# A change to a kernel

A Trainium2 kernel in raw Bass. Each change is traced through the code before it is run; then its result is given, and at the end why.

## The kernel

This version passes the check below. Parts that the changes do not touch are left out, as marked.

~~~python
import concourse.bass as bass
from concourse import mybir
from contextlib import ExitStack, contextmanager
import numpy as np
P=128
F32=mybir.dt.float32; F16=mybir.dt.float16; BF16=mybir.dt.bfloat16; U32=mybir.dt.uint32
ALU = mybir.AluOpType
ACT = mybir.ActivationFunctionType
X_AX=mybir.AxisListType.X
NB,T,D,NH=8,512,256,256
C=16
I=128; NE=16; NX=NE+1
HEADS,DH,PM=16,64,4
PAIRS=HEADS//2
KV=T+PM
INNER_=HEADS*DH
MASKED=-1e30
RANK=8
H0,K0=16,4
LH,LMK,TAPS,PINV=8,64,33,6
LI=LH*DH; LP=LH//2; GROUP=T//LMK; EDGES=32768; ECH=EDGES//P; EGRP=4; WIN=P+TAPS-1
CPG=EGRP*P
NGRP=EDGES//CPG
PRE=4
# ... lines 25 to 36 left out
def make_ident(nc, ident):
    with ExitStack() as ctx:
        s=ctx.enter_context(semaphores(nc,"ident_"))("step")
        with nc.Block() as blk:
            @blk.gpsimd
            def _(pool):
                nc.gpsimd.memset(ident[:,:],0.0).then_inc(s,1)
# ... lines 44 to 56 stand in the diff
            ctx.enter_context(nc.allow_non_contiguous_dma(reason="a few small vectors"))
# ... lines 58 to 67 stand in the diff
            nc.gpsimd.memset(ones[:,:],1.0).then_inc(const,1)
# ... lines 69 to 118 stand in the diff
            const,dv,ac,st,conv_in,line_out,taps_in,zeroed=[sem1(n) for n in "const,dv,ac,st,conv_in,line_out,taps_in,zeroed".split(",")]
            block=c1.enter_context(nc.Block())
            @block.gpsimd
            def _(pool):
                nc.gpsimd.memset(line[:,:],0.0).then_inc(zeroed,1)
                nc.gpsimd.memset(one[:,:],1.0).then_inc(const,1)
                nc.gpsimd.memset(qbd[:,:,:,:],0.0).then_inc(const,1)
                nc.gpsimd.memset(klbd[:,:,:],0.0).then_inc(const,1)
                nc.gpsimd.memset(bd[:,:],0.0).then_inc(const,1)
                nc.gpsimd.memset(A2b[:,:,:],0.0).then_inc(const,1)
                pool.wait_ge(const,5)
                for h in range(2): nc.gpsimd.memset(bd[h*DH:(h+1)*DH,h*DH:(h+1)*DH],1.0).then_inc(const,1)
            @block.sync
            def _(sp):
                sp.wait_ge(zeroed,1)
                sp.dma_start(line[:,P-1:P-1+TAPS],conv).then_inc(conv_in,16)
                sp.wait_ge(conv_in,16)
                sp.dma_start(taps_dram,line[:,:].rearrange("h (a l) -> h a l",a=1).broadcast_to([LH,P,P-1+WIN])).then_inc(line_out,16)
                sp.wait_ge(line_out,16)
                L=P-1+WIN
                sp.dma_start(taps[:,:,:],bass.AP(taps_dram.tensor,P-1,[[L-1,P],[P*L,LH],[1,WIN]])).then_inc(taps_in,16)
                sp.wait_ge(taps_in,16)
            @block.vector
            def _(dve):
# ... lines 143 to 150 stand in the diff
                step(i)
                dve.wait_ge(st,4)
                step(nc.vector.tensor_copy(kT[:,:,:],B[:,:,:]))
                def soft(ps,dst,w,done):
                    r=lambda a: a.rearrange("p j (b m) -> p j b m",m=LMK)
                    for j in range(LP): i=nc.vector.tensor_reduce(out=mx[:,w,j],in_=ps[:,j].rearrange("p (b m) -> p b m",m=LMK),axis=X_AX,op=ALU.max)
                    step(i)
                    for j in range(LP): i=nc.vector.tensor_tensor(dst[:,j].rearrange("p (b m) -> p b m",m=LMK),ps[:,j].rearrange("p (b m) -> p b m",m=LMK),mx[:,w,j:j+1].rearrange("p a b -> p b a").broadcast_to([P,8,LMK]),ALU.subtract)
                    step(i)
                    dve.wait_ge(ac,done)
# ... lines 161 to 172 left out
                dve.wait_ge(ac,6)
# ... lines 174 to 190 left out
            def _(act):
                act.wait_ge(const,5); act.wait_ge(st,1)
                for h in range(2):
                    for j in range(LP):
                        i=nc.scalar.activation(qbd[h*DH:(h+1)*DH,j,:,h*DH:(h+1)*DH],A[h*DH:(h+1)*DH,j].rearrange("p (b m) -> p b m",m=LMK),ACT.Copy,scale=DH**-0.5/GROUP)
                i.then_inc(ac,1)
                act.wait_ge(st,3)
# ... lines 198 to 208 stand in the diff
                nc.scalar.activation(A1T[:,:,:],A[:,:,:],ACT.Copy).then_inc(ac,1)
            @block.tensor
            def _(pe):
                def proj(ps,part,src):
# ... lines 213 to 229 stand in the diff
                pe.wait_ge(ac,3)
# ... lines 231 to 253 stand in the diff
            sem2=c2.enter_context(semaphores(nc,"pinv_"))
            xt=sb2("xt",[P,LP,P]); z=sb2("z",[P,LP,P]); zt=sb2("zt",[P,LP,P]); y=sb2("y",[P,LP,P]); r=sb2("r",[P,LP,P]); t1=sb2("t1",[P,LP,P]); t2=sb2("t2",[P,LP,P]); o=sb2("o",[P,LP,T])
            ps=[c2.enter_context(nc.psum_tensor(f"pinv_ps{i}",[P,512],F32)) for i in range(4)]; po=c2.enter_context(nc.psum_tensor("pinv_po",[P,4,512],F32))
            dv,ac,st=[sem2(n) for n in ("dv","ac","st")]
            idl=ident[:,:].rearrange("p (a n) -> p a n",a=1).broadcast_to([P,LP,P])
            f=lambda a: a.rearrange("p j n -> p (j n)")
            g=lambda a: a.rearrange("p (j n) -> p j n",j=LP)
            block=c2.enter_context(nc.Block())
            @block.tensor
            def _(pe):
# ... lines 264 to 271 left out
                pe.wait_ge(dv,3)
                for it in range(PINV):
                    n=3+5*it
                    pe.wait_ge(dv,n); prod(ps[0],xt,z)
                    pe.wait_ge(dv,n+2); prod(ps[1],y,r)
                    pe.wait_ge(dv,n+3)
                    if it: pe.wait_ge(ac,it)
                    prod(ps[2],y,r)
                    pe.wait_ge(dv,n+4)
                    prod(ps[1],zt,r)
                    prod(ps[2],r,zt)
                pe.wait_ge(dv,3+5*PINV); pe.wait_ge(ac,PINV)
# ... lines 284 to 296 left out
            def _(dve):
                c_=[0]
                def step(i):
                    c_[0]+=1; i.then_inc(dv,1); dve.wait_ge(dv,c_[0])
# ... lines 301 to 330 left out
def adjacency_stage(nc, XT, HT, xg, rows_in, cols_in, vals_in, wq_w, wk_w, wv_w, wv_b, cols_dram):
    I32=mybir.dt.int32
    with ExitStack() as ctx:
        sb=lambda n,s,d=F32: ctx.enter_context(nc.sbuf_tensor("adj_"+n,s,d))
        sem=ctx.enter_context(semaphores(nc,"adj_"))
        ones=sb("ones",[P,P]); alpha=sb("alpha",[P,T]); wv=sb("wv",[P,2,D]); bv=sb("bv",[P,2])
        EB=4; en=sb("en",[P,EB,2,T]); enced=sem("enced")
        def at_b(X,b): return X[:,:,b,:]
        with ExitStack() as c1:
            sb1=lambda n,s,d=F32: c1.enter_context(nc.sbuf_tensor("edge_"+n,s,d))
# ... lines 341 to 349 left out
            w_in,cols_i,rows_i,cols_out,const,enc_made,proj,khi,prep,matched,gathered,weighed,high,low,placed,total,products,spread,maxed,exped,alphad,dvp=[sem1(n) for n in "w_in,cols_i,rows_i,cols_out,const,enc_made,proj,khi,prep,matched,gathered,weighed,high,low,placed,total,products,spread,maxed,exped,alphad,dvp".split(",")]
# ... lines 351 to 386 left out
                def step(i):
                    c_[0]+=1; i.then_inc(dvp,1); dve.wait_ge(dvp,c_[0])
# ... lines 389 to 473 left out
        value,xled,sigd,squared,diffed,moved,mixed,doubled=[sem(n) for n in "value,xled,sigd,squared,diffed,moved,mixed,doubled".split(",")]
# ... lines 475 to 525 left out
def lstm_stage(nc, XT, HT, wx, wh, bias, h0T, g, W2, ident, T=T):
    with ExitStack() as ctx:
        sb=lambda n,s,d=F32: ctx.enter_context(nc.sbuf_tensor(n,s,d))
        sem=ctx.enter_context(semaphores(nc,"lstm_"))
# ... lines 530 to 540 left out
        ones=sb("ones_rows",[P,C//2*NB],F16)
# ... lines 542 to 658 left out
        def _(dve):
# ... lines 660 to 690 left out
            for q in range(4):
                for k in range(2):
                    at=(q*2+k)*BR
# ... lines 694 to 696 left out
class Core: pass
def attention_core(nc, XT, HT, c_):
    NP_,BPI,PM,rope=c_.pairs,c_.batch_per_turn,c_.pm,c_.rope
    W_=NP_*P
    S=NP_*BPI
    QT=T//P
# ... lines 703 to 720 left out
    with ExitStack() as ctx:
        sb=lambda n,s,d=F32: ctx.enter_context(nc.sbuf_tensor(c_.name+"_"+n,s,d))
        sem=ctx.enter_context(semaphores(nc,c_.name+"_"))
# ... lines 724 to 726 left out
        QK=sb("QK",[P,4,2,2,PM+T],F16)
# ... lines 728 to 734 left out
        s_ps=ctx.enter_context(nc.psum_tensor(c_.name+"_sp",[P,2,512],F32)); st_ps=ctx.enter_context(nc.psum_tensor(c_.name+"_stp",[P,2,512],F32)); acc=ctx.enter_context(nc.psum_tensor(c_.name+"_acc",[P,2,512],F32))
        mtp=s_ps[:,0,:].bitcast(BF16)
        h_hi,h_ready,cleared,proj,evac,turned,summed,hi,lo,pm_kept=[sem(n) for n in "h_hi,h_ready,cleared,proj,evac,turned,summed,hi,lo,pm_kept".split(",")]
# ... lines 738 to 740 left out
        st_done,exped,p_low,pv_done,inverted,o_ready,o_turned,o_kept=[sem(n) for n in "st_done,exped,p_low,pv_done,inverted,o_ready,o_turned,o_kept".split(",")]
# ... lines 742 to 751 left out
        def _(pe):
            pe.wait_ge(cleared,6)
            def project(it,j):
                n,what=divmod(j,2); m=n%NP_
                pe.wait_ge(evac,it*2*S+j)
                if what==0:
                    pe.wait_ge(added[0],batches_out(it,n-2))
                    if m==0:
                        pe.wait_ge(h_ready,2*(it*BPI+n//NP_)+2)
                        if not rope: pe.wait_ge(c_.w_ready,it*BPI+n//NP_+1)
# ... lines 762 to 765 left out
                last.then_inc(proj,1)
# ... lines 767 to 780 left out
            def scores(it,n,g):
                if g==0:
                    pe.wait_ge(hi,it*2*S+2*n+2)
                    if rope: pe.wait_ge(pm_kept,it*S+n+1)
                    pe.wait_ge(m_copied,it*S+n)
                pe.wait_ge(maxed,it*S*NG+n*NG+g)
                q=QK[:,n%4,0]; k_=QK[:,n%4,1]; at=0
                for qt in GROUPS[g]:
                    w_=min(key_columns(qt),T)
# ... lines 790 to 800 stand in the diff
                pe.sem_inc(pe_passed,1)
                for qt in range(QT): last=nc.tensor.transpose(mtp[:,qt*P:(qt+1)*P],mparts[:,qt,:],c_.identb[:,:])
                last.then_inc(m_turned,1)
            def scores_T(it,n,t):
# ... lines 805 to 809 left out
                for tt in ([t,QT] if rope and t==QT-1 else [t]):
                    q0=first_query(tt); rows=PM if tt==QT else P; at=0 if tt==t else T-first_query(t); w_=T-q0
                    for h in range(2): nc.tensor.matmul(st_ps[0:rows,h,at:at+w_],c_.ones[head(h),0:rows],mT[head(h),q0:T],start=(tt==t),stop=False,skip_group_check=True)
                    for i,(qpart,kpart) in enumerate(((0,0),(1,0),(0,1))):
# ... lines 814 to 820 stand in the diff
                if t==0:
                    pe.wait_ge(o_ready,it*S+n)
                    pe.wait_ge(v_low,it*S+n+1)
                if rope and t==QT-1: pe.wait_ge(tail_in[n%4],16*(it*(S//4)+n//4+1))
                for tt in ([t,QT] if rope and t==QT-1 else [t]):
                    for h in range(2):
                        for a in query_tiles(tt):
                            at=weights_at(tt,a); out=acc[:,h,a*(DH+1):(a+1)*(DH+1)]
                            for p,part,wide in ((PH,0,DH+1),(PH,1,DH),(PL,0,DH+1)):
                                last=nc.tensor.matmul(out[:,0:wide],p[:,h,at:at+P],V[:,n%4,tt,part,h,0:wide],start=(tt==0 and a==0 and p is PH and part==0),stop=(tt==(ROWS-1) and p is PL),skip_group_check=True)
# ... lines 831 to 836 left out
            def outputs(it,n,m,pairs):
# ... lines 838 to 840 left out
                for q in pairs:
# ... lines 842 to 844 left out
                    else: last=nc.tensor.matmul((pj,vo)[m][:,:],c_.wo[:,q,m*P:(m+1)*P],ao[:,q,:],start=(q==0),stop=(q==NP_-1))
                if pairs[-1]==NP_-1: last.then_inc(o_done[m],1)
            def rope_slot(it,s):
# ... lines 848 to 850 left out
                if s>=0 and after_outputs(s+1): project_values(it,s+1)
                if s>=1: values(it,s-1,0); values(it,s-1,1)
                if s>=0: turn_max(it,s)
                if s>=1: values(it,s-1,2); values(it,s-1,3)
# ... lines 855 to 862 stand in the diff
                if not after_outputs(s+2): project_values(it,s+2)
                if out: outputs(it,s-1,1,(2,3,4,5)); outputs(it,s-1,0,(4,5,6,7))
                if s>=0: scores_T(it,s,2)
                if out: outputs(it,s-1,1,(6,7))
            def flat_slot(it,s):
# ... lines 868 to 871 left out
                if s>=0: scores(it,s,3)
# ... lines 873 to 891 left out
        def _(dve):
# ... lines 893 to 911 left out
            def maxima(it,n,g):
                dve.wait_ge(s_done,it*S*NG+n*NG+g+1)
                at=0
                for qt in GROUPS[g]:
                    w_=min(key_columns(qt),T)
# ... lines 917 to 919 left out
            def split_max(it,n):
                base=(it*S+n)*(2 if rope else 1)
# ... lines 922 to 930 left out
            def low_weights(it,n,t):
                dve.wait_ge(exped,it*S*QT+n*QT+t+1)
                w_=T-first_query(t); at=written(t)
                i=nc.vector.tensor_tensor(PL[:,:,at:at+w_],P32[:,t%2,:,0:w_],PH[:,:,at:at+w_],ALU.subtract)
                if rope and t==QT-1:
                    at=written(QT)
# ... lines 937 to 941 left out
            def normalise(it,n):
                dve.wait_ge(pv_done,it*S*QT+n*QT+QT)
                if n: dve.wait_ge(o_turned,it*S+n)
                sums=acc[:,:,0:QT*(DH+1)].rearrange("p h (a d) -> p h a d",a=QT)
# ... lines 946 to 984 left out
        if rope:
            @block.sync
            def _(sp):
                sp.wait_ge(cleared,6)
                def tail_rows(b,n):
                    rows=c_.tails[bass.ds(b,1),:,n%NP_].rearrange("a m part h d -> (a m) part h d")
# ... lines 991 to 999 left out
        def _(act):
            act.wait_ge(cleared,6)
            def high(it,j):
# ... lines 1003 to 1005 left out
                dst=QK[:,n%4,1,0,PM:PM+T] if what else QK[:,n%4,0,0,0:T]
# ... lines 1007 to 1010 left out
            def exps(it,n,t):
                act.wait_ge(st_done,it*S*QT+n*QT+t+1)
                if n: act.wait_ge(pv_done,it*S*QT+(n-1)*QT+t+1)
                w_=T-first_query(t); at=written(t)
# ... lines 1015 to 1061 left out
        def _(pool):
# ... lines 1063 to 1069 left out
            def low(it,j):
                n,what=divmod(j,2)
                pool.wait_ge(hi,it*2*S+j+1)
                dst=QK[:,n%4,what,:,PM:PM+T] if what else QK[:,n%4,0,:,0:T]
                nc.gpsimd.tensor_tensor(dst[:,1],rot_of(j),dst[:,0],ALU.subtract).then_inc(lo,1)
            def low_tokens(it,n):
                for k in range(2):
                    pool.wait_ge(h_hi,2*(it*BPI+n//NP_)+k+1)
                    nc.gpsimd.tensor_tensor(h_of(n)[:,1,k,PM:PM+T],sliced(HT,k,batch(it,n)),h_of(n)[:,0,k,PM:PM+T],ALU.subtract).then_inc(h_ready,1)
# ... lines 1079 to 1095 left out
def attention_stage(nc, XT, HT, w_qkvT, w_outT, pmT, pmV, rope, ident, tails):
    with ExitStack() as ctx:
        sb=lambda n,s,d=F32: ctx.enter_context(nc.sbuf_tensor("att_"+n,s,d))
        sem=ctx.enter_context(semaphores(nc,"att_"))
# ... lines 1100 to 1106 stand in the diff
            st=sb1("st",[P,NCH,2,512]); pk32=sb1("pk",[P,PAIRS,PM]); pv32=sb1("pv",[PMR,PAIRS,P]); pvh=sb1("pvh",[PMR,PAIRS,P],F16); wo32=sb1("wo",[P,PAIRS,D])
            last=sb1("last",[P,2,2,TR],F16); low_last=sb1("last32",[P,2,TR]); kept=sb1("kept",[TR,2,INNER_],F16)
            ps=c1.enter_context(nc.psum_tensor("attw_ps",[TR,2,512],F32))
            sem1=c1.enter_context(semaphores(nc,"attw_"))
# ... lines 1111 to 1114 left out
            def _(sp):
# ... lines 1116 to 1120 left out
                sp.dma_start(tab[:,:,:],rope).then_inc(tab_in,16)
                sp.wait_ge(kept_hi,2)
                rows=tails.rearrange("b m n part h d -> (b m) n part (h d)")
                sp.dma_start(rows[:,:,0],kept[:,0].rearrange("p (n e) -> p n e",e=P)).then_inc(written,16)
                sp.wait_ge(kept_lo,2)
                sp.dma_start(rows[:,:,1],kept[:,1].rearrange("p (n e) -> p n e",e=P)).then_inc(written,16)
# ... lines 1127 to 1149 left out
            def _(dve):
                by_batch=lambda x: x.rearrange("p k (b m) -> p k b m",m=PM)
                nc.vector.tensor_copy(by_batch(low_last[:,:,:]),HT[:,:,:,T-PM:T]).then_inc(last_tokens,1)
# ... lines 1153 to 1156 left out
                nc.vector.tensor_copy(identb[:,:],ident[:,:]).then_inc(pmh,1)
                nc.vector.memset(pmv[:,:,:],0.0).then_inc(pmh,1)
                for i,c in enumerate(ORDER):
                    dve.wait_ge(hi,i+1)
                    nc.vector.tensor_tensor(w[:,1,:,c*512:(c+1)*512],st[:,c],w[:,0,:,c*512:(c+1)*512],ALU.subtract).then_inc(lo,1)
                    if i in (2,3):
                        dve.wait_ge(kept_hi,i-1)
                        at=slice((i-2)*512,(i-1)*512)
                        nc.vector.tensor_tensor(kept[:,1,at],ps[:,i-2],kept[:,0,at],ALU.subtract).then_inc(kept_lo,1)
                dve.wait_ge(ldk,48)
                dve.wait_ge(pmh,2)
                nc.vector.tensor_copy(pmk[:,:,0],pk32[:,:,:]).then_inc(pmh,1)
                nc.vector.tensor_copy(pmv[0:PM],pv32[0:PM]).then_inc(pmh,1)
                nc.vector.tensor_copy(pvh[32:32+PM],pv32[32:32+PM]).then_inc(pmh,1)
                dve.wait_ge(pmh,5)
                nc.vector.tensor_tensor(pmk[:,:,1],pk32[:,:,:],pmk[:,:,0],ALU.subtract).then_inc(pmh,1)
                nc.vector.tensor_tensor(pmv[32:32+PM],pv32[32:32+PM],pvh[32:32+PM],ALU.subtract).then_inc(pmh,1)
                dve.wait_ge(wo_hi,1)
                nc.vector.tensor_tensor(wo[:,1],wo32[:,:,:],wo[:,0],ALU.subtract).then_inc(pmh,1)
            @block.gpsimd
            def _(pool):
                n=[0]
                def step(i):
# ... lines 1180 to 1190 stand in the diff
def rope_table():
    inv=np.float32(1.0)/np.power(np.float32(10000.0),np.arange(0,DH,2,dtype=np.float32)/np.float32(DH)).astype(np.float32)
    f=(np.arange(T,dtype=np.float32)[:,None]*inv[None,:]).astype(np.float32)
    f=np.repeat(f,2,axis=-1).T
    sign=np.where(np.arange(DH)%2==0,-1,1).astype(np.float32)[:,None]
    one=np.stack([np.cos(f),np.sin(f)*sign],1).astype(np.float32)
    return np.ascontiguousarray(np.concatenate([one,one],0))
def ffn0_stage(nc, XT, HT, Wq,bq,Wk,bk,Wv,bv,Wr,br,Wo,bo, ident, g_dram, i_dram):
    with ExitStack() as ctx:
        sb=lambda n,s,d=F32: ctx.enter_context(nc.sbuf_tensor("sel_"+n,s,d))
# ... lines 1201 to 1203 left out
        identb=sb("identb",[P,P],BF16); ones=sb("ones",[P,P],BF16); gated_bias=sb("gated_bias",[P,NB,NP0])
        with ExitStack() as c1:
            sb1=lambda n,s,d=F32: c1.enter_context(nc.sbuf_tensor("pick_"+n,s,d))
            sem=c1.enter_context(semaphores(nc,"pick_"))
            wr=sb1("wr",[P,2,H0]); brs=sb1("br",[1,H0]); one=sb1("one",[1,NB]); hm=sb1("hm",[P,2,NB]); lg=sb1("lg",[NB,H0]); heads_i=sb1("heads_i",[P,NB*K0,H0],I32); heads=sb1("heads",[P,NB*K0,H0]); idb=sb1("idb",[P,NB*K0],I32); idf=sb1("idf",[P,NB*K0]); is_head=sb1("is_head",[P,NB*K0,H0]); term=sb1("term",[P,3,NB*K0,H0]); bt=sb1("bt",[P,3,H0]); sc=sb1("sc",[NB,8]); dist=sb1("dist",[NB,H0]); top=sb1("top",[NB,8]); ti=sb1("ti",[NB,8],U32); e4=sb1("e4",[NB,K0]); g=sb1("g",[NB,K0])
            pl=c1.enter_context(nc.psum_tensor("pick_l",[P,512],F32))
            ld,ldb,ids,mean,lgd,dv,ex,den,wr_out,picked,bl,e0s,all_biases,spread=[sem(n) for n in "ld,ldb,ids,mean,lgd,dv,ex,den,wr_out,picked,bl,e0s,all_biases,spread".split(",")]
            block=c1.enter_context(nc.Block())
            @block.sync
            def _(sp):
# ... lines 1214 to 1216 left out
                sp.dma_start(wo[:,:,:],Wo.rearrange("(a p) n -> p a n",p=P)).then_inc(ldb,16)
# ... lines 1218 to 1251 left out
                def step(i):
                    n[0]+=1; i.then_inc(dv,1); dve.wait_ge(dv,n[0])
# ... lines 1254 to 1288 left out
        c.bias=lambda b,what,n: bias[:,bass.ds(b,1),what,n]
# ... lines 1290 to 1311 left out
def cond1_stage(nc, XT, HT, g):
    BR=NB*RANK
    with ExitStack() as ctx:
        sb=lambda n,s,d=F32: ctx.enter_context(nc.sbuf_tensor("adapt_"+n,s,d))
        sem=ctx.enter_context(semaphores(nc,"adapt_"))
        up,down,mask,wT,wR,nw,eps,ones=[g[n] for n in "up,down,mask,wT,wR,nw,eps,ones".split(",")]
        XB=3
# ... lines 1319 to 1321 left out
        w_hi,w_lo,x_hi,x_first,x_lo,u_done,u_hi,u_lo,mid_done,mid_hi,gelled,mid_lo,v_done,v_hi,v_lo,o_done,added,squared,summed,rooted,inverted,scaled=[sem(n) for n in "w_hi,w_lo,x_hi,x_first,x_lo,u_done,u_hi,u_lo,mid_done,mid_hi,gelled,mid_lo,v_done,v_hi,v_lo,o_done,added,squared,summed,rooted,inverted,scaled".split(",")]
# ... lines 1323 to 1365 left out
            def sums(b):
                pe.wait_ge(squared,b+1)
                if b: pe.wait_ge(rooted,b)
                for k in range(2): last=nc.tensor.matmul(ps_n[:,:],ones[:,:],sq[:,k],start=(k==0),stop=(k==1))
                last.then_inc(summed,1)
# ... lines 1371 to 1460 left out
    at={"gate":0,"up":2*I,"down":4*I}[w]+k*I
    n=D if w=="down" else I
    return wall[:,part,x,at:at+n] if isinstance(x,int) else wall[:,part,bass.ds(x,1),at:at+n].rearrange("p a n -> p (a n)")
def rnn_dispatch_stage(nc, XT, HT, Wx, Wh, bias, h0T, gate_w, gate_b, swg, swu, swd, ewg, ewu, ewd, ident, wall, tile_row, last_row, group_experts, pad, pad_row, rows_dram):
    with ExitStack() as ctx:
        sb=lambda n,s,d=F32: ctx.enter_context(nc.sbuf_tensor("rnn_"+n,s,d))
        sem=ctx.enter_context(semaphores(nc,"rnn_"))
# ... lines 1468 to 1491 left out
        tagged=[sem(f"tagged{c}") for c in range(2)]; sent=[sem(f"sent{c}") for c in range(2)]; dv=sem("dv"); first_rows=sem("first_rows"); dve_passed=sem("dve_passed"); pool_passed=sem("pool_passed")
        def pre(st,par): return banks[:,st,par,0:2*W].rearrange("p (u s b) -> p u s b",u=2,b=NB)
        def h_tile(k,sp): return hist[:,k,sp].rearrange("p b s -> p (b s)")
        base=HT[:,:,:,:].rearrange("p k b t -> p (k b t)").rearrange("p (j d) -> p j d",d=D)
# ... lines 1496 to 1631 left out
            def step(half,cs,st,first=False):
                par=cs%2; j=cs//2
                for hpart,ready,wparts in ((0,hi_ready,(0,1)),(1,h_ready,(0,))):
                    if not (first and cs==0): pe.wait_ge(ready, half*C+cs)
                    for k in range(2):
                        for u in range(2):
                            for wpart in wparts:
                                last=nc.tensor.matmul(pre(st,par)[:,u,j], whp[:,wpart,k,u*P:u*P+P], hp[:,k,hpart], start=False,stop=True,skip_group_check=True)
                last.then_inc(pre_ready,1)
# ... lines 1641 to 1693 left out
            def step(half,cs,st):
                par=cs%2; j=cs//2
                act.wait_ge(pre_ready, half*C+cs+1)
                nc.scalar.activation(hp[:,:,0], pre(st,par)[:,:,j], ACT.Tanh).then_inc(hi_ready,1)
                nc.scalar.activation(hist[:,:,st,:,cs], pre(st,par)[:,:,j], ACT.Tanh).then_inc(h_fp32,1)
# ... lines 1699 to 1788 left out
            def step(half,cs,st):
                dve.wait_ge(h_fp32, half*C+cs+1)
                nc.vector.tensor_tensor(hp[:,:,1], hist[:,:,st,:,cs], hp[:,:,0], ALU.subtract).then_inc(h_ready,1)
# ... lines 1792 to 1862 left out
def expert_stage(nc, XT, HT, ident, wall, tile_row, last_row, group_experts, pad, pad_row, rows_dram, found_dram, out):
    NT=NB*T//P; REGION=NB*T+P; FULL=2*NT; MAXT=FULL+NE; ROW=D+2; I32=mybir.dt.int32
    base=HT[:,:,:,:].rearrange("p k b t -> p (k b t)").rearrange("p (j d) -> p j d",d=D)
    room=XT[:,:,:,:].rearrange("p k b t -> p (k b t)")
    with ExitStack() as c2:
        sb2=lambda n,s,d=F32: c2.enter_context(nc.sbuf_tensor("exp_"+n,s,d))
        sem2=c2.enter_context(semaphores(nc,"exp_"))
        G=4; NG=MAXT//G; NF=FULL//G; NC=NT//G; XB=6; YB=4
        ps=lambda n,s,d=F32: c2.enter_context(nc.psum_tensor("exp_"+n,s,d))
        px=[ps(f"turned{i}",[P,2,4,P],F16) for i in range(2)]; ph=[ps(f"hg{i}",[P,512]) for i in range(2)]; pu=[ps(f"hu{i}",[P,512]) for i in range(2)]; pd=[ps(f"out{i}",[P,2,D]) for i in range(2)]
        identh=sb2("identh",[P,P],F16)
# ... lines 1874 to 1876 left out
        idh=sem2("identh"); loaded=[sem2(f"loaded{i}") for i in range(XB)]; turned=sem2("turned"); xt_kept=[sem2(f"turned_kept{i}") for i in range(2)]; up_done=sem2("up_done"); silu=sem2("silu"); product=sem2("product"); hi=sem2("hi"); lo=sem2("lo"); down=sem2("down"); y_kept=[sem2(f"y_kept{i}") for i in range(2)]; scattered=[sem2(f"scattered{i}") for i in range(YB)]
# ... lines 1878 to 2001 left out
def prepare_stage(nc, wx, wh, bias, g, early, ident):
    with ExitStack() as ctx:
        sem1=ctx.enter_context(semaphores(nc,"gen_"))
        sq=ctx.enter_context(nc.sbuf_tensor("gen_sq",[NB,D],F32)); st=ctx.enter_context(nc.sbuf_tensor("gen_stats",[NB,5],F32)); cT=ctx.enter_context(nc.sbuf_tensor("gen_cT",[P,2,NB],F32))
        ps_c=ctx.enter_context(nc.psum_tensor("gen_ps_c",[P,512],F32)); ps_h=ctx.enter_context(nc.psum_tensor("gen_ps_h",[P,512],F32))
        const=sem1("const"); dv=sem1("dv"); root=sem1("root"); turned=sem1("turned"); hid=sem1("hid"); gel=sem1("gel"); doubled=sem1("doubled"); early_in=sem1("early_in"); weights_in=sem1("weights_in")
        c,w1,b1,ga,be,hT,ones,eps,mask=[g[n] for n in "c,w1,b1,gamma,beta,hT,ones,eps,mask".split(",")]
# ... lines 2009 to 2025 left out
        def _(dve):
            n=[0]
            def step(i):
                n[0]+=1; i.then_inc(dv,1); dve.wait_ge(dv,n[0])
# ... lines 2030 to 2042 left out
            for w in (wx[:,:,3*NH:4*NH],wh[:,:,3*NH:4*NH],bias[:,3*NH:4*NH]): nc.vector.tensor_scalar(w,w,2.0,None,ALU.mult).then_inc(doubled,1)
            dve.wait_ge(doubled,3)
        @block.scalar
        def _(act):
            act.wait_ge(dv,5); act.wait_ge(const,3)
            nc.scalar.activation(st[:,2:3],st[:,1:2],ACT.Sqrt,scale=1.0/D,bias=st[:,4:5]).then_inc(root,1)
# ... lines 2049 to 2053 left out
        def _(pe):
            pe.wait_ge(dv,7)
            for k in range(2): i=nc.tensor.transpose(ps_c[:,k*NB:(k+1)*NB],c[:,k*P:(k+1)*P],ident[0:NB,0:NB])
            i.then_inc(turned,1)
            pe.wait_ge(dv,9)
# ... lines 2059 to 2061 left out
def build(nc, a, out):
    with ExitStack() as ctx:
        sb=lambda n,s,d=F32: ctx.enter_context(nc.sbuf_tensor(n,s,d))
        XT=sb("XT",[P,2,NB,T]); HT=sb("HT",[P,2,NB,T]); ident=sb("ident",[P,P]); h0T=sb("h0T",[P,2,NB])
        taps_dram=nc.dram_tensor("taps_scratch",[LH,P,P-1+WIN],F32).ap(); cols_dram=nc.dram_tensor("cols_scratch",[EDGES],F16).ap()
        g_dram=nc.dram_tensor("gates_scratch",[NB,K0],F32).ap(); i_dram=nc.dram_tensor("picked_scratch",[NB,K0],mybir.dt.int32).ap()
        rows_dram=nc.dram_tensor("expert_rows_scratch",[NE*(NB*T+2*P)+2*P,D+2],mybir.dt.int32).ap(); found_dram=nc.dram_tensor("expert_found_scratch",[2*NB*T+2*NE*P,D],F32).ap()
        tails_dram=nc.dram_tensor("value_tails_scratch",[NB,PM,PAIRS,2,2,DH],F16).ap()
# ... lines 2070 to 2081 stand in the diff
        soon=late.enter_context(ExitStack())
        for n,shape in (("c",[NB,D]),("w1",[P,2,D]),("b1",[P,2]),("b2",[P,4,2,RANK]),("gamma",[P,2]),("beta",[P,2]),("hT",[P,2,NB])): g[n]=soon.enter_context(nc.sbuf_tensor("gen_"+n,shape,F32))
        wx,wh,bias=[soon.enter_context(nc.sbuf_tensor("lstm_"+n,shape,F32)) for n,shape in (("wx",[P,2,4*NH]),("wh",[P,2,4*NH]),("bias",[1,4*NH]))]
        by_p=lambda x: a[x].rearrange("(k p) n -> p k n",p=P)
        vector=lambda x: a[x].rearrange("(k p) -> p k",p=P)
        early=[
            (g["c"][:,:],a["cond_1024"]),(g["w1"][:,:,:],by_p("L1_cond_W1")),(g["b1"][:,:],vector("L1_cond_bias1")),(g["gamma"][:,:],vector("L1_cond_ln_gamma")),(g["beta"][:,:],vector("L1_cond_ln_beta")),(wx[:,:,:],by_p("L0_cond2_Wx")),(wh[:,:,:],by_p("L0_cond2_Wh")),(bias[:,:],a["L0_cond2_b"].rearrange("(a n) -> a n",a=1)),(g["nw"][:,:],vector("L1_attn_norm_weight")),
            (g["up"][:,:,:],by_p("L1_cond_base_upT")),(g["down"][:,:,:],by_p("L1_cond_base_down"))]+[(g["b2"][:,q],a["L1_cond_bias2"].rearrange("(q k p r) -> q p k r",q=4,k=2,r=RANK)[q]) for q in range(4)]
        prepare_stage(nc,wx,wh,bias,g,early,ident)
        lstm_stage(nc,XT,HT,wx,wh,bias,h0T,g,a["L1_cond_W2"],ident)
# ... lines 2092 to 2134 left out
~~~

## The check

Each version is built for the chip and then run in the instruction-level simulator with its race detector on. The run must end, and the outputs must be finite and agree with the reference within bounds. A version can fail by a data race, a semaphore race, a deadlock, NaN or inf, wrong values, a read of memory that it has not written, or a refusal by the build. The simulator fills memory that was never written with NaN and refuses most reads of bytes that still belong to an earlier tile.

## Change 1, to the kernel above

~~~diff
--- before.py
+++ after.py
@@ -44,13 +44,14 @@
                 pool.wait_ge(s,1)
                 nc.gpsimd.affine_select(out=ident[:,:],in_=ident[:,:],compare_op=ALU.not_equal,fill=1.0,base=0,pattern=[[-1,P]],channel_multiplier=1).then_inc(s,1)
                 pool.wait_ge(s,2)
-def dense_stage(nc, XT, HT, x, xT, condT, wT_in, h0T, loads):
+def dense_stage(nc, XT, HT, x, xT, condT, wT_in, h0T, lm, loads):
     with ExitStack() as ctx:
         sb=lambda n,s,d=F32: ctx.enter_context(nc.sbuf_tensor("mod_"+n,s,d))
         sem=ctx.enter_context(semaphores(nc,"mod_"))
-        W=sb("W",[P,2,D]); xn=sb("xn",[P,2,2,2*D]); wy=sb("wy",[P,2,2,D]); sq=sb("sq",[P,2,D]); rt=sb("rt",[P,D]); dn=sb("dn",[P,D]); eps=sb("eps",[P,1]); ones=sb("ones",[P,P]); ysc=sb("ysc",[P,2,NB])
-        ps_n=ctx.enter_context(nc.psum_tensor("mod_ps_n",[P,512],F32)); ps_d=ctx.enter_context(nc.psum_tensor("mod_ps_d",[P,2,2,512],F32))
-        x_in=[sem(f"x_in{i}") for i in range(2)]; w_in,h_in,xt_in,rest_in,const,yscaled,modded,squared,summed,rooted,inverted,mixed,kept=[sem(n) for n in "w_in,h_in,xt_in,rest_in,const,yscaled,modded,squared,summed,rooted,inverted,mixed,kept".split(",")]
+        XB=4; WB=3
+        W=sb("W",[P,2,D]); xn=sb("xn",[P,XB,2,2*D]); wy=sb("wy",[P,WB,2,D]); sq=sb("sq",[P,2,2,D]); rt=sb("rt",[P,2,D]); dn=sb("dn",[P,2,D]); eps=sb("eps",[P,1]); ones=sb("ones",[P,P]); ysc=sb("ysc",[P,2,NB])
+        ps_n=ctx.enter_context(nc.psum_tensor("mod_ps_n",[P,2,512],F32)); ps_d=ctx.enter_context(nc.psum_tensor("mod_ps_d",[P,2,2,512],F32))
+        x_in=[sem(f"x_in{i}") for i in range(XB)]; w_in,h_in,xt_in,rest_in,const,yscaled,modded,squared,summed,rooted,inverted,mixed,kept,meaned=[sem(n) for n in "w_in,h_in,xt_in,rest_in,const,yscaled,modded,squared,summed,rooted,inverted,mixed,kept,meaned".split(",")]
         block=ctx.enter_context(nc.Block())
         @block.sync
         def _(sp):
@@ -58,10 +59,10 @@
             sp.dma_start(h0T[:,:,:],condT).then_inc(h_in,16)
             sp.dma_start(W[:,:,:],wT_in.rearrange("(k p) o -> p k o",p=P)).then_inc(w_in,16)
             for b in range(NB):
-                if b>=2: sp.wait_ge(mixed,b-1)
-                sp.dma_start(xn[:,b%2],x[b].rearrange("(k i h) f -> i k (h f)",k=2,h=2)).then_inc(x_in[b%2],16)
+                if b>=XB: sp.wait_ge(mixed,b-XB+1)
+                sp.dma_start(xn[:,b%XB],x[b].rearrange("(k i h) f -> i k (h f)",k=2,h=2)).then_inc(x_in[b%XB],16)
+            for dst,src in loads: sp.dma_start(dst,src).then_inc(rest_in,16)
             sp.dma_start(XT[:,:,:,:],xT).then_inc(xt_in,16)
-            for dst,src in loads: sp.dma_start(dst,src).then_inc(rest_in,16)
             sp.wait_ge(xt_in,16); sp.wait_ge(rest_in,16*len(loads))
         @block.gpsimd
         def _(pool):
@@ -69,50 +70,63 @@
             nc.gpsimd.memset(eps[:,:],1e-8).then_inc(const,1)
         @block.vector
         def _(dve):
-            dve.wait_ge(h_in,16); dve.wait_ge(w_in,16)
+            dve.wait_ge(h_in,16)
             nc.vector.tensor_scalar(ysc[:,:,:],h0T[:,:,:],D**-0.5,None,ALU.mult).then_inc(yscaled,1)
-            dve.wait_ge(yscaled,1)
+            def landmarks(b):
+                dve.wait_ge(kept,b+1)
+                for k in range(2): i=nc.vector.tensor_reduce(out=lm[:,k,b*LMK:(b+1)*LMK],in_=HT[:,k,b,:].rearrange("p (m g) -> p m g",g=GROUP),axis=X_AX,op=ALU.add)
+                i.then_inc(meaned,1)
             for b in range(NB):
-                if b>=2: dve.wait_ge(mixed,b-1)
-                for k in range(2): nc.vector.tensor_scalar(wy[:,b%2,k],W[:,k],ysc[:,k,b:b+1],None,ALU.mult).then_inc(modded,1)
-                dve.wait_ge(modded,2*b+2); dve.wait_ge(summed,b)
-                nc.vector.tensor_tensor(sq[:,:,:],wy[:,b%2],wy[:,b%2],ALU.mult).then_inc(squared,1)
                 dve.wait_ge(rooted,b+1)
-                nc.vector.reciprocal(dn[:,:],rt[:,:]).then_inc(inverted,1)
+                if b>=2: dve.wait_ge(kept,b-1)
+                nc.vector.reciprocal(dn[:,b%2],rt[:,b%2]).then_inc(inverted,1)
+                if b: landmarks(b-1)
                 dve.wait_ge(mixed,b+1); dve.wait_ge(inverted,b+1)
                 for k in range(2):
                     for h in range(2):
-                        i=nc.vector.tensor_tensor(HT[:,k,b,h:T:2],ps_d[:,b%2,k,h*D:(h+1)*D],dn[:,:],ALU.mult)
+                        i=nc.vector.tensor_tensor(HT[:,k,b,h:T:2],ps_d[:,b%2,k,h*D:(h+1)*D],dn[:,b%2],ALU.mult)
                 i.then_inc(kept,1)
+            landmarks(NB-1)
         @block.scalar
         def _(act):
-            act.wait_ge(const,2)
+            act.wait_ge(const,2); act.wait_ge(yscaled,1); act.wait_ge(w_in,16)
+            def modulate(b):
+                if b>=WB: act.wait_ge(mixed,b-WB+1)
+                for k in range(2): nc.scalar.activation(wy[:,b%WB,k],W[:,k],ACT.Copy,scale=ysc[:,k,b:b+1]).then_inc(modded,1)
+                act.wait_ge(modded,2*b+2)
+                if b>=2: act.wait_ge(summed,b-1)
+                nc.scalar.activation(sq[:,b%2],wy[:,b%WB],ACT.Square).then_inc(squared,1)
+            modulate(0)
             for b in range(NB):
+                if b+1<NB: modulate(b+1)
                 act.wait_ge(summed,b+1)
-                if b: act.wait_ge(inverted,b)
-                nc.scalar.activation(rt[:,:],ps_n[:,0:D],ACT.Sqrt,bias=eps[:,0:1]).then_inc(rooted,1)
+                if b>=2: act.wait_ge(inverted,b-1)
+                nc.scalar.activation(rt[:,b%2],ps_n[:,b%2,0:D],ACT.Sqrt,bias=eps[:,0:1]).then_inc(rooted,1)
         @block.tensor
         def _(pe):
             pe.wait_ge(const,2)
+            def sums(b):
+                pe.wait_ge(squared,b+1)
+                if b>=2: pe.wait_ge(rooted,b-1)
+                for k in range(2): i=nc.tensor.matmul(ps_n[:,b%2,0:D],ones[:,:],sq[:,b%2,k],start=(k==0),stop=(k==1))
+                i.then_inc(summed,1)
+            sums(0)
             for b in range(NB):
-                pe.wait_ge(squared,b+1)
-                if b: pe.wait_ge(rooted,b)
-                for k in range(2): i=nc.tensor.matmul(ps_n[:,0:D],ones[:,:],sq[:,k],start=(k==0),stop=(k==1))
-                i.then_inc(summed,1)
-                pe.wait_ge(x_in[b%2],16*(b//2+1))
+                if b+1<NB: sums(b+1)
+                pe.wait_ge(x_in[b%XB],16*(b//XB+1))
                 if b>=2: pe.wait_ge(kept,b-1)
                 for f in range(2):
                     for h in range(2):
-                        for k in range(2): i=nc.tensor.matmul(ps_d[:,b%2,f,h*D:(h+1)*D],xn[:,b%2,k,h*D+f*P:h*D+(f+1)*P],wy[:,b%2,k],start=(k==0),stop=(k==1))
+                        for k in range(2): i=nc.tensor.matmul(ps_d[:,b%2,f,h*D:(h+1)*D],xn[:,b%XB,k,h*D+f*P:h*D+(f+1)*P],wy[:,b%WB,k],start=(k==0),stop=(k==1))
                 i.then_inc(mixed,1)
-def nystrom_stage(nc, HT, wqkv, out_w, out_b, conv, xg, ident, taps_dram):
+def nystrom_stage(nc, HT, lm, wqkv, out_w, out_b, conv, xg, ident, taps_dram):
     with ExitStack() as ctx:
         sb=lambda n,s,d=F32: ctx.enter_context(nc.sbuf_tensor("lm_"+n,s,d))
         v=sb("v",[P,4,LI]); A1T=sb("A1T",[P,LP,T]); A3T=sb("A3T",[P,4,LP,P]); A2b=sb("A2b",[P,LP,P]); i3=sb("i3",[P,LP]); rs=sb("rs",[P,1]); bd=sb("bd",[P,P]); taps=sb("taps",[P,LH,WIN])
         with ExitStack() as c1:
             sb1=lambda n,s,d=F32: c1.enter_context(nc.sbuf_tensor("land_"+n,s,d))
             sem1=c1.enter_context(semaphores(nc,"land_"))
-            lm=sb1("mean",[P,2,NB*LMK]); qbd=sb1("qbd",[P,LP,NB,P]); kl=sb1("kl",[P,LP,NB*LMK]); klbd=sb1("klbd",[P,LP,P])
+            qbd=sb1("qbd",[P,LP,NB,P]); kl=sb1("kl",[P,LP,NB*LMK]); klbd=sb1("klbd",[P,LP,P])
             qT=sb1("qT",[P,LP,T]); kT=sb1("kT",[P,LP,T]); A1=sb1("A1",[P,4,LI]); A2=sb1("A2",[P,LP,NB*LMK]); A3=sb1("A3",[P,LP,T])
             mx=sb1("mx",[P,3,LP,8]); s1=sb1("s1",[P,2,LP,8]); cm=sb1("cm",[P,LP+2]); m2=sb1("m2",[1,8]); line=sb1("line",[LH,P-1+WIN]); one=sb1("one",[1,P])
             A=c1.enter_context(nc.psum_tensor("land_A",[P,4,512],F32)); B=c1.enter_context(nc.psum_tensor("land_B",[P,4,512],F32))
@@ -143,8 +157,6 @@
                 c_=[0]
                 def step(i):
                     c_[0]+=1; i.then_inc(dv,1); dve.wait_ge(dv,c_[0])
-                for k in range(2): i=nc.vector.tensor_reduce(out=lm[:,k,:],in_=HT[:,k,:,:].rearrange("p b (m g) -> p (b m) g",g=GROUP),axis=X_AX,op=ALU.add)
-                step(i)
                 dve.wait_ge(const,5); dve.wait_ge(st,2)
                 nc.vector.tensor_scalar(kl[:,:,:],B[:,:,:],1.0/GROUP,None,ALU.mult)
                 for h in range(2): i=nc.vector.tensor_scalar(klbd[h*DH:(h+1)*DH,:,h*DH:(h+1)*DH],B[h*DH:(h+1)*DH,:,0:LMK],1.0/GROUP,None,ALU.mult)
@@ -198,11 +210,11 @@
                 nc.scalar.activation(qT[:,:,:],A[:,:,:],ACT.Copy,scale=DH**-0.5).then_inc(ac,1)
                 act.wait_ge(st,5)
                 nc.scalar.activation(v[:,:,:],A[:,:,:],ACT.Copy).then_inc(ac,1)
-                act.wait_ge(dv,5)
+                act.wait_ge(dv,4)
                 nc.scalar.activation(A2[:,:,:],A2[:,:,:],ACT.Exp).then_inc(ac,1)
-                act.wait_ge(dv,10)
+                act.wait_ge(dv,9)
                 nc.scalar.activation(A1[:,:,:],A1[:,:,:],ACT.Exp).then_inc(ac,1)
-                act.wait_ge(dv,15)
+                act.wait_ge(dv,14)
                 for j in range(LP): i=nc.scalar.activation(A3[:,j],B[:,j],ACT.Exp,bias=mx[:,2,j,1:2],accum_out=mx[:,2,j,2:3])
                 i.then_inc(ac,1)
                 act.wait_ge(st,10)
@@ -213,17 +225,16 @@
                     for j in range(LP):
                         for k in range(2): i=nc.tensor.matmul(ps[:,j,:],wqkv[:,k,part*LI+j*P:part*LI+(j+1)*P],src[k],start=(k==0),stop=(k==1))
                     i.then_inc(st,1)
-                pe.wait_ge(dv,1)
                 proj(A,0,[lm[:,k,:] for k in range(2)])
                 proj(B,1,[lm[:,k,:] for k in range(2)])
                 tok=[HT[:,k,0,:] for k in range(2)]
                 pe.wait_ge(ac,1); proj(A,0,tok)
-                pe.wait_ge(dv,2); proj(B,1,tok)
+                pe.wait_ge(dv,1); proj(B,1,tok)
                 pe.wait_ge(ac,2)
                 for t in range(4):
                     for k in range(2): i=nc.tensor.matmul(A[:,t,:],HT[:,k,0,t*P:(t+1)*P],wqkv[:,k,2*LI:3*LI],start=(k==0),stop=(k==1))
                 i.then_inc(st,1)
-                pe.wait_ge(dv,3)
+                pe.wait_ge(dv,2)
                 for j in range(LP):
                     for b in range(NB): i=nc.tensor.matmul(B[:,j,b*LMK:(b+1)*LMK],qbd[:,j,b],kl[:,j,b*LMK:(b+1)*LMK],start=True,stop=True)
                 i.then_inc(st,1)
@@ -231,23 +242,23 @@
                 for t in range(4):
                     for j in range(LP): i=nc.tensor.matmul(A[:,t,j*P:(j+1)*P],qT[:,j,t*P:(t+1)*P],klbd[:,j],start=True,stop=True)
                 i.then_inc(st,1)
-                pe.wait_ge(dv,5)
+                pe.wait_ge(dv,4)
                 for j in range(LP): i=nc.tensor.matmul(B[:,j,:],qbd[:,j,0],kT[:,j],start=True,stop=True)
                 i.then_inc(st,1)
-                pe.wait_ge(dv,14); pe.wait_ge(ac,6); pe.wait_ge(const,7)
+                pe.wait_ge(dv,13); pe.wait_ge(ac,6); pe.wait_ge(const,7)
                 for j in range(LP): i=nc.tensor.matmul(B[:,j,:],bd[:,:],A2[:,j],start=True,stop=True)
                 i.then_inc(st,1)
                 for j in range(LP):
                     for t in range(4): i=nc.tensor.transpose(A[:,j,t*P:(t+1)*P],A1[:,t,j*P:(j+1)*P],ident[:,:])
                 i.then_inc(st,1)
-                pe.wait_ge(dv,17)
+                pe.wait_ge(dv,16)
                 for t in range(4):
                     for j in range(LP): i=nc.tensor.transpose(B[:,t,j*P:(j+1)*P],A3[:,j,t*P:(t+1)*P],ident[:,:])
                 i.then_inc(st,1)
-                pe.wait_ge(dv,18); pe.wait_ge(ac,7)
+                pe.wait_ge(dv,17); pe.wait_ge(ac,7)
                 for q in range(2): i=nc.tensor.transpose(A[0:1,0,q*P:(q+1)*P],cm[:,q:q+1],ident[:,:])
                 i.then_inc(st,1)
-                pe.wait_ge(dv,22)
+                pe.wait_ge(dv,21)
                 nc.tensor.matmul(A[:,1,0:1],one[:,:],m2[:,3:4],start=True,stop=True).then_inc(st,1)
         with ExitStack() as c2:
             sb2=lambda n,s,d=F32: c2.enter_context(nc.sbuf_tensor("pinv_"+n,s,d))
@@ -790,11 +801,14 @@
                     for h in range(2): last=nc.tensor.matmul(s_ps[:,h,at:at+w_],q[head(h),0,qt*P:(qt+1)*P],k_[head(h),0,0:w_],start=True,stop=not rope,skip_group_check=True)
                     if rope:
                         c0=P*qt+PM
-                        for h in range(2): last=nc.tensor.matmul(s_ps[:,h,at+c0:at+w_],c_.identb[:,:],c_.after[:,0:w_-c0],start=False,stop=True,skip_group_check=True)
+                        for h in range(2):
+                            for r in (0,DH):
+                                e=min(r+DH,w_-c0)
+                                last=nc.tensor.matmul(s_ps[:,h,at+c0+r:at+c0+e],c_.afterT[r:r+DH,:],c_.identb[r:r+DH,r:e],start=False,stop=True,skip_group_check=True)
                     at+=w_
                 if rope and GROUPS[g]==(QT-2,):
                     for h in range(2): nc.tensor.matmul(s_ps[:,h,at:at+PM],q[head(h),0,T-P:T],k_[head(h),0,T:T+PM],start=True,stop=False,skip_group_check=True)
-                    for h in range(2): last=nc.tensor.matmul(s_ps[:,h,at:at+PM],c_.identb[:,:],c_.after[:,P-PM:P],start=False,stop=True,skip_group_check=True)
+                    for h in range(2): last=nc.tensor.matmul(s_ps[:,h,at:at+PM],c_.afterT[DH:P,:],c_.identb[DH:P,P-PM:P],start=False,stop=True,skip_group_check=True)
                 last.then_inc(s_done,1)
             def turn_max(it,n):
                 pe.wait_ge(m_ready,it*S+n+1)
@@ -814,7 +828,10 @@
                         for h in range(2): last=nc.tensor.matmul(st_ps[0:rows,h,at:at+w_],k_[head(h),kpart,tt*P:tt*P+rows],q[head(h),qpart,q0:T],start=False,stop=(i==2 and not rope),skip_group_check=True)
                     if rope:
                         d0=PM if tt==0 else 0; d1=PM if tt==QT else P
-                        for h in range(2): last=nc.tensor.matmul(st_ps[0:rows,h,at:at+d1-d0],c_.after[:,0:rows],c_.identb[:,d0:d1],start=False,stop=True,skip_group_check=True)
+                        for h in range(2):
+                            for r in ((0,DH) if d1>DH else (0,)):
+                                a=max(r,d0); e=min(r+DH,d1)
+                                last=nc.tensor.matmul(st_ps[0:rows,h,at+a-d0:at+e-d0],c_.after[r:r+DH,0:rows],c_.identb[r:r+DH,a:e],start=False,stop=True,skip_group_check=True)
                 last.then_inc(st_done,1)
             def values(it,n,t):
                 pe.wait_ge(p_low,it*S*QT+n*QT+t+1)
@@ -855,8 +872,8 @@
                 if s>=0: scores_T(it,s,0)
                 if s>=-1: scores(it,s+1,0)
                 project(it,2*(s+2)+1)
+                if s>=-1: scores(it,s+1,1)
                 if s>=1: turn_outputs(it,s-1)
-                if s>=-1: scores(it,s+1,1)
                 if s>=0: scores_T(it,s,1)
                 if out: outputs(it,s-1,1,(0,1)); outputs(it,s-1,0,(0,1,2,3))
                 if s>=-1: scores(it,s+1,2)
@@ -1100,7 +1117,7 @@
         PMR=32+PM
         w=sb("w",[P,2,2,3*INNER_],F16)
         wo=sb("wo",[P,2,PAIRS,D],F16); tab=sb("rope",[P,2,T]); pmk=sb("pmk",[P,PAIRS,2,PM],F16); pmv=sb("pmv",[PMR,PAIRS,P],F16)
-        after=sb("after",[P,P],BF16); ones=sb("ones",[P,P],BF16); identb=sb("identb",[P,P],BF16); identh=sb("identh",[PMR,P],F16)
+        after=sb("after",[P,P],BF16); afterT=sb("afterT",[P,P],BF16); ones=sb("ones",[P,P],BF16); identb=sb("identb",[P,P],BF16); identh=sb("identh",[PMR,P],F16)
         with ExitStack() as c1:
             sb1=lambda n,s,d=F32: c1.enter_context(nc.sbuf_tensor("attw_"+n,s,d))
             NCH=3*INNER_//512; ORDER=(4,5,0,1,2,3); TR=NB*PM
@@ -1180,11 +1197,13 @@
                     n[0]+=1; i.then_inc(g,1); pool.wait_ge(g,n[0])
                 step(nc.gpsimd.memset(after[:,:],0.0))
                 step(nc.gpsimd.affine_select(out=after[:,:],in_=after[:,:],compare_op=ALU.is_ge,fill=MASKED,base=0,pattern=[[-1,P]],channel_multiplier=1))
+                step(nc.gpsimd.memset(afterT[:,:],0.0))
+                step(nc.gpsimd.affine_select(out=afterT[:,:],in_=afterT[:,:],compare_op=ALU.is_ge,fill=MASKED,base=0,pattern=[[1,P]],channel_multiplier=-1))
                 step(nc.gpsimd.memset(ones[:,:],1.0))
                 step(nc.gpsimd.memset(identh[:,:],0.0))
                 for r in (0,32):
                     step(nc.gpsimd.affine_select(out=identh[r:r+PM,:],in_=identh[r:r+PM,:],compare_op=ALU.not_equal,fill=1.0,base=0,pattern=[[-1,P]],channel_multiplier=1))
-        c=Core(); c.pairs=PAIRS; c.rope=True; c.pm=PM; c.w=w; c.wo=wo; c.tab=tab; c.pmk=pmk; c.pmv=pmv; c.after=after; c.ones=ones; c.identb=identb; c.identh=identh; c.ident=ident; c.name='att'
+        c=Core(); c.pairs=PAIRS; c.rope=True; c.pm=PM; c.w=w; c.wo=wo; c.tab=tab; c.pmk=pmk; c.pmv=pmv; c.after=after; c.afterT=afterT; c.ones=ones; c.identb=identb; c.identh=identh; c.ident=ident; c.name='att'
         c.tails=tails
         c.batch_per_turn=BPI_ATT; c.h_buffers=BPI_ATT; c.w_of=lambda n: w
         attention_core(nc,XT,HT,c)
@@ -2070,12 +2089,12 @@
         make_ident(nc,ident)
         with ExitStack() as c:
             sb0=lambda n,s: c.enter_context(nc.sbuf_tensor(n,s,F32))
-            wqkv=sb0("lm_wqkv",[P,2,3*LI]); out_w=sb0("lm_out_w",[P,LP,D]); out_b=sb0("lm_out_b",[P,2]); xg=sb0("xg",[P,2,T])
-            dense_stage(nc,XT,HT,a["x"],a["xT"],a["condT"],a["L0_cond_weightT"],h0T,[
+            wqkv=sb0("lm_wqkv",[P,2,3*LI]); out_w=sb0("lm_out_w",[P,LP,D]); out_b=sb0("lm_out_b",[P,2]); xg=sb0("xg",[P,2,T]); lm=sb0("lm_mean",[P,2,NB*LMK])
+            dense_stage(nc,XT,HT,a["x"],a["xT"],a["condT"],a["L0_cond_weightT"],h0T,lm,[
                 (wqkv[:,:,:],a["L0_attn_qkv_w"].rearrange("(k p) n -> p k n",p=P)),
                 (out_w[:,:,:],a["L0_attn_out_w"].rearrange("(k p) n -> p k n",p=P)),
                 (out_b[:,:],a["L0_attn_out_b"].rearrange("(k p) -> p k",p=P))])
-            nystrom_stage(nc,HT,wqkv,out_w,out_b,a["L0_attn_taps"],xg,ident,taps_dram)
+            nystrom_stage(nc,HT,lm,wqkv,out_w,out_b,a["L0_attn_taps"],xg,ident,taps_dram)
             adjacency_stage(nc,XT,HT,xg,a["adj_rowsT"],a["L0_attn_adj_cols"],a["adj_valsT"],a["L0_attn_wq"],a["L0_attn_wk"],a["L0_attn_wv_w"],a["L0_attn_wv_b"],cols_dram)
         late=ctx.enter_context(ExitStack()); g={}
         for n,shape in (("up",[P,2,D]),("down",[P,2,D]),("mask",[NB*RANK,NB]),("wT",[P,4,2,NB*RANK]),("wR",[NB*RANK,2,D]),("nw",[P,2]),("eps",[P,1]),("ones",[P,P])): g[n]=late.enter_context(nc.sbuf_tensor("adapt_"+n,shape,F32))
~~~

### Trace

1. Hunks, in order.
 - dense_stage header: new argument `lm`; `xn` 4 slots, `wy` 3, `sq`/`rt`/`dn` 2; `ps_n` grows to 2 banks; 4 `x_in` semaphores; new `meaned`.
 - dense sync: slot reuse by `XB`; `loads` queued before `XT`.
 - dense vector/scalar/tensor: modulation and squaring move to ScalarE, sums run one batch ahead, landmark reduction enters VectorE.
 - nystrom: `lm` becomes an argument; the first `step` goes; dv thresholds fall by one.
 - attention: mask matmuls split into two 64-row halves, new `afterT`; `scores(it,s+1,1)` moves before `turn_outputs`.
 - build: `lm_mean` allocated in the outer scope.

2. Space in dense. PSUM: `ps_n` has 2 banks and `ps_d` has 4, so 6 of 8. SBUF per partition: XT and HT are 32 KiB each, xn 16, wy 6, sq 4, rt and dn 2 each, wqkv 12, out_w, xg and lm 4 each. This is far below the limit. `lm` lives 4 KiB longer through adjacency, whose buffers are partly left out, so that total cannot be formed. `afterT` adds 256 bytes.

3. xn slots. Can batch 4 overwrite slot 0 early? SP does `wait_ge(mixed,b-XB+1)`: b=4 waits mixed 1, so batch 0 was consumed; b=7 waits 4, so batch 3 was. PE waits `x_in[b%XB]` for `16*(b//XB+1)`: 16 at b=3, 32 at b=4. The second DMA on a slot starts only after the first completed and was read, so no two DMAs share a semaphore in flight.

4. wy and sq on ScalarE. modulate(0) waits w_in and yscaled, writes wy[0] with two increments, waits modded 2, then squares into sq[0]. modulate(2) waits summed 1, so sums(0) has read sq[0]. modulate(3) waits mixed 1, so batch 0 has left wy[0]. modulate(7) waits mixed 5 (batch 4, slot 1) and summed 6 (batch 5, sq[1]). PE's later wy read follows squared b+1, itself after modded. The per-partition scale `ysc[:,k,b:b+1]` is a [P,1] fp32 pointer, which the Trainium skill's ScalarE page says ACTIVATE accepts.

5. ps_n, rt, dn. sums(2) waits rooted 1, so ACT has read bank 0. Sqrt at b=2 waits inverted 1, so rt[0] was consumed. The reciprocal at b=2 waits kept 1, so dn[0] was consumed. At b=7 the values are rooted 6, inverted 6 and kept 6: batch 5, the same parity. PE writes the other ps_n bank while ACT reads, so there is no collision. ps_d keeps its `kept,b-1` guard.

6. Is there a cycle in dense? At iteration b ACT needs mixed b-1 and summed b before modulate(b+1), and PE has issued both using earlier squares. PE needs squared b+2 for sums(b+1), which ACT gives before waiting summed b+1. PE's mixed b+1 needs kept b-1. DVE's reciprocal b needs rooted b+1, which does not depend on mixed b+1. At b=7 neither look-ahead is issued. No cycle closes.

7. Landmarks. `dve.wait_ge(kept,b+1)` precedes the read of HT batch b; kept comes from the last of four in-order VectorE writes. Each lm slice is `b*LMK:(b+1)*LMK`, eight slices of 64 covering 512. `meaned` is never waited on, so who orders lm for PE in nystrom? The old nystrom read HT on VectorE with no wait on the last `kept`, and PE read DMA-loaded wqkv that only SP had waited for. Those cross-block reads need completion at the end of a Block; the lm read rests on the same boundary, not on `meaned`.

8. Nystrom counts. Without the reduction, dv 1 is kl/klbd, 2 is kT, 3 is the A2 maximum, 4 the A2 subtraction. `proj(B,1,tok)` now waits 1 (B read), the A2 product waits 2 (kT copied), exp waits 4. The rest fall 5→4 (TensorE, before the `kT[:,j]` product), 10→9, 15→14, 14→13, 17→16, 18→17, 22→21. All ScalarE and TensorE waits on dv in this block are printed and shifted; VectorE's `step` counts itself. The removed PE wait guarded lm alone; A and B have no earlier user in the block.

9. afterT values. `after` keeps zero where p-j>=0, so it is MASKED for j>p. `afterT` keeps zero where j-p>=0, so it is MASKED for p>j: afterT[p,q]=after[q,p]. Memset and select are separated by `step`. Both come before the attention block that reads them. Whether another engine waits on an absolute count of `g` is in left-out lines.

10. Scores mask by hand. For r=0, out[q,j] is the sum over p in 0..63 of afterT[p,q]·I[p,j], which is after[q,j] for j<64. For r=64, columns 64..e. With last tile c0=388 and w_=512, w_-c0=124, so e=124 and the second half writes 60 columns. The extra four columns use `identb[DH:P,P-PM:P]`, rows 124..127, inside the second half. Operands start at partitions 0 or 64 on both sides, which fits the tile rule.

11. scores_T mask. tt=0: d0=4; halves write columns 4..63 and 64..127 at offsets 0 and 60. Middle tt: 0..63 and 64..127. tt=QT: d1=4, one half, a=0, e=4. Every original column is added once. Zero times -1e30 stays finite.

12. Do halves in different row tiles hurt? `for r in (0,DH)` sends rows 0-63 and then 64-127 into the same bank h, where the full-K mask used one row tile. The PSUM page warns that different row tiles writing one bank × quadrant together can collide on silicon. The two mask halves name disjoint columns, while the QK product they add onto came earlier on the same queue; the TensorE page states MATMULs complete in program order, which covers the accumulate order but does not remove the bank warning. This stays an open hardware hazard. Whether the simulator's detector models row-tile concurrency inside TensorE is not shown.

13. The moved scores call. scores(s+1,1) needs maxed from group 0 of s+1. Could VectorE need turn_outputs(s-1) first? normalise(n) waits `o_turned,it*S+n`, so normalise(s-1) needs turn_outputs(s-2), one slot earlier, and normalise(s) needs turn_outputs(s-1). The printed waits give no cycle unless VectorE puts normalise(s) before maxima(s+1,0); yet normalise(s) needs values of s from the next slot. The body of turn_outputs, with its PSUM target, is left out.

14. Weighing. Counts, slots and mask algebra close. The riskiest new accesses are the two row halves in one PSUM bank: step 12 closes their accumulate order by TensorE's program order, but leaves bank concurrency open, and it is the leading way to fail (a bank conflict). lm without a wait closes on the Block boundary. A pass is forecast, with that reservation.

Verdict before the run: it passes the check (chance of passing: 66 in 100).

### Result

The version failed with a data race.

~~~text
PsumBankConflict: PSUM bank conflict (core 0): PE WRITE(att_sp) and the earlier PE WRITE(att_sp) both use PSUM bank 2, partitions 0-31, and nothing orders them: the earlier instruction is PE instruction #34657 and engine PE is only synchronized with PE instructions through #34623. PSUM collision: two Tensor Engine matmuls from different row tiles (stationary operands at SBUF partitions 0 and 64, tiling mode 64x128) write the same PSUM bank quadrant (partitions 0-127 and 0-127) without ordering. The PE array runs different row tiles of one tiling mode concurrently; on trn2 this is NRT error 1004 (PSUM_COLLISION) at 4 or more fp32 columns per matmul and silently wrong sums at 1-2 columns.
Prior Instruction I-39152 :  PE Matmult out=[dt.float32@att_sp_set+4:[[1024, 128], [1, 64]]] in=[dt.bfloat16@att_identb_set:[[128, 64], [1, 64]], dt.bfloat16@att_afterT_set:[[128, 64], [1, 128]]] start_tensor_calc=False stop_tensor_calc=True tile_size=(64, 128) tile_position=(0, 0) 
Current Instruction I-39153 :  PE Matmult out=[dt.float32@att_sp_set+68:[[1024, 128], [1, 64]]] in=[dt.bfloat16@att_identb_set+8256:[[128, 64], [1, 64]], dt.bfloat16@att_afterT_set+8192:[[128, 64], [1, 128]]] start_tensor_calc=False stop_tensor_calc=True tile_size=(64, 128) tile_position=(64, 0) 
~~~

## Why change 1 failed

Another version passed the same check. Against the failing version (the hunks that bear on the fault; 2 others are left out):

~~~diff
--- before.py
+++ after.py
@@ -801,14 +801,11 @@
                     for h in range(2): last=nc.tensor.matmul(s_ps[:,h,at:at+w_],q[head(h),0,qt*P:(qt+1)*P],k_[head(h),0,0:w_],start=True,stop=not rope,skip_group_check=True)
                     if rope:
                         c0=P*qt+PM
-                        for h in range(2):
-                            for r in (0,DH):
-                                e=min(r+DH,w_-c0)
-                                last=nc.tensor.matmul(s_ps[:,h,at+c0+r:at+c0+e],c_.afterT[r:r+DH,:],c_.identb[r:r+DH,r:e],start=False,stop=True,skip_group_check=True)
+                        for h in range(2): last=nc.tensor.matmul(s_ps[:,h,at+c0:at+w_],c_.identb[:,:],c_.after[:,0:w_-c0],start=False,stop=True,skip_group_check=True)
                     at+=w_
                 if rope and GROUPS[g]==(QT-2,):
                     for h in range(2): nc.tensor.matmul(s_ps[:,h,at:at+PM],q[head(h),0,T-P:T],k_[head(h),0,T:T+PM],start=True,stop=False,skip_group_check=True)
-                    for h in range(2): last=nc.tensor.matmul(s_ps[:,h,at:at+PM],c_.afterT[DH:P,:],c_.identb[DH:P,P-PM:P],start=False,stop=True,skip_group_check=True)
+                    for h in range(2): last=nc.tensor.matmul(s_ps[:,h,at:at+PM],c_.identb[:,:],c_.after[:,P-PM:P],start=False,stop=True,skip_group_check=True)
                 last.then_inc(s_done,1)
             def turn_max(it,n):
                 pe.wait_ge(m_ready,it*S+n+1)
@@ -828,10 +825,7 @@
                         for h in range(2): last=nc.tensor.matmul(st_ps[0:rows,h,at:at+w_],k_[head(h),kpart,tt*P:tt*P+rows],q[head(h),qpart,q0:T],start=False,stop=(i==2 and not rope),skip_group_check=True)
                     if rope:
                         d0=PM if tt==0 else 0; d1=PM if tt==QT else P
-                        for h in range(2):
-                            for r in ((0,DH) if d1>DH else (0,)):
-                                a=max(r,d0); e=min(r+DH,d1)
-                                last=nc.tensor.matmul(st_ps[0:rows,h,at+a-d0:at+e-d0],c_.after[r:r+DH,0:rows],c_.identb[r:r+DH,a:e],start=False,stop=True,skip_group_check=True)
+                        for h in range(2): last=nc.tensor.matmul(st_ps[0:rows,h,at:at+d1-d0],c_.after[:,0:rows],c_.identb[:,d0:d1],start=False,stop=True,skip_group_check=True)
                 last.then_inc(st_done,1)
             def values(it,n,t):
                 pe.wait_ge(p_low,it*S*QT+n*QT+t+1)
~~~

The added loop `for r in (0,DH):` in `scores` splits the mask matmul by contraction rows. The stationary operand `c_.afterT[r:r+DH,:]` starts at SBUF partition 0, then 64, so the two halves occupy row tiles (0, 0) and (64, 0) of the 64x128 mode. Both write bank `h` of `s_ps`, with no wait between.

The message's offsets fit `h=0`, `qt=0`, `at=0`: `c0=4`, so the first half writes columns 4 to 67 and the second 68 to 131. The columns are disjoint, but bank 2 and its quadrants are shared. Issuing both on one engine does not order them.

The rule is in the message and on the Trainium skill's PSUM page: different row tiles of one tiling mode may not write one bank quadrant at the same time, and software must order them.

The repair restores `c_.identb[:,:]` against `c_.after[:,0:w_-c0]`, one 128-row matmul per head, and undoes the same split in `scores_T`. This removes the pair, a cure rather than a silenced check. The 64-row score matmuls that stay use `s_ps[:,h]`: one bank per head, likely one row tile each, as `head` is not printed.

A run on a chip would be at risk too: that page measured error 1004 at 4 or more fp32 columns per matmul, and these write 64 (this kernel on a chip: not run).

The trace in hindsight. Step 12 went wrong. It found the exact pair, then said that program order "covers the accumulate order" and left bank concurrency as "an open hardware hazard". Step 14 still forecast a pass. It left open whether the detector models row tiles, and the result reports the bank conflict as a data race.

The code settled it: `c_.afterT[r:r+DH,:]` with `r` 0 and 64, outputs both in `s_ps[:,h,...]`, no wait between. The TensorE page says such tiles run concurrently, and the PSUM page gives the measured error for them. Its in-order completion statement does not lift that exception. Step 12 also missed a second kind of pair: each head's score matmul likely fills one row tile (`head` is not printed), so one of that head's two mask halves adds into the same bank from the other row tile.

Step 10's "fits the tile rule" checked only the start partitions. Step 11 checked the mask algebra in `scores_T` but not its banks: two halves also enter `st_ps[...,h,...]` there, a likely second conflict (not run), which the passing version lacks.

Step 7 closed `lm` on a Block boundary that it did not show; the printed hunks of the passing version leave that handover as it was.

To carry over. When a matmul is split along its contraction rows, list each half's row tile and output bank; two row tiles of one mode must not write one bank quadrant without ordering, even at disjoint columns on one queue.
